# A change to a kernel

A Trainium2 kernel in raw Bass. Each change is traced through the code before it is run; then its result is given, and at the end why.

## The inputs

The reference program's inputs, by name, type and shape:

~~~text
r_x: float32 [1024, 2048]
ids: int32 [1024, 4]
tbl_0: float32 [10000, 4]
tbl_1: float32 [100000, 4]
tbl_2: float32 [10000, 4]
tbl_3: float32 [100000, 4]
W_top1: float32 [2560, 512]
b_top1: float32 [512]
W_top2: float32 [512, 256]
b_top2: float32 [256]
W_top3: float32 [256, 1]
L0_rec_er_W1: float32 [2048, 2048]
L0_rec_er_b1: float32 [2048]
L0_rec_er_g1: float32 [2048]
L0_rec_er_be1: float32 [2048]
L0_rec_er_W2: float32 [2048, 2048]
L0_rec_er_b2: float32 [2048]
L0_rec_ei_W1: float32 [2048, 2048]
L0_rec_ei_b1: float32 [2048]
L0_rec_ei_g1: float32 [2048]
L0_rec_ei_be1: float32 [2048]
L0_rec_ei_W2: float32 [2048, 2048]
L0_rec_ei_b2: float32 [2048]
L0_rec_Wq_r: float32 [512, 512]
L0_rec_bq_r: float32 [512]
L0_rec_Wq_i: float32 [512, 512]
L0_rec_bq_i: float32 [512]
L0_rec_Wk_r: float32 [512, 512]
L0_rec_bk_r: float32 [512]
L0_rec_Wk_i: float32 [512, 512]
L0_rec_bk_i: float32 [512]
L0_rec_Wv_r: float32 [512, 512]
L0_rec_bv_r: float32 [512]
L0_rec_Wv_i: float32 [512, 512]
L0_rec_bv_i: float32 [512]
L0_rec_Wo_r: float32 [512, 512]
L0_rec_bo_r: float32 [512]
L0_rec_Wo_i: float32 [512, 512]
L0_rec_bo_i: float32 [512]
L0_rec_int_Wr: float32 [4, 512, 512]
L0_rec_int_Wi: float32 [4, 512, 512]
L0_rec_meas_Mr: float32 [512, 512]
L0_rec_meas_Mi: float32 [512, 512]
L0_rec_post_W: float32 [512, 512]
L0_rec_post_b: float32 [512]
L0_rec_post_g: float32 [512]
L0_rec_post_be: float32 [512]
~~~

## The kernel

This version passes the check below. Parts that the changes do not touch are left out, as marked.

~~~python
from contextlib import ExitStack
import concourse.bass as bass
from concourse import mybir
F32 = mybir.dt.float32
F32R = mybir.dt.float32r
I32 = mybir.dt.int32
U32 = mybir.dt.uint32
ALU = mybir.AluOpType
ACT = mybir.ActivationFunctionType
AX_X = mybir.AxisListType.X
P = 128
BATCH, IN, HID, D, N, OUT, HEADS, TOP2 = 1024, 2048, 2048, 512, 4, 512, 8, 256
HD = D // HEADS
# ... lines 14 to 20 stand in the diff
    CH = 4
    G_S1R, G_TOP, G_S1I, G_S2R, G_S2I, GROUPS = 0, 4, 5, 9, 13, 17
    PAIRS = GROUPS * SLOTS
# ... lines 24 to 30 stand in the diff
        w_hi, w_lo = sb("w_hi", [P, 2, 2, 512], F32R), sb("w_lo", [P, 2, 2, 512], F32R)
        staged = sb("staged", [P, 2, 2, BH])
        scratch = sb("scratch", [P, 2, BH])
        colsum, rstd = sb("colsum", [P, BH]), sb("rstd", [P, BH])
        cols = sb("enc_columns", [P, 2, 4, KT])
        mean_w, eps = sb("mean_w", [P, P]), sb("eps", [P, 1])
        zeros = sb("zeros", [P, BH])
# ... lines 38 to 43 stand in the diff
        xhi_ready, xlo_ready = sem("xhi_ready"), sem("xlo_ready")
        acc_done, drained = sem("acc_done"), sem("drained")
        summed, stats_made = sem("summed"), sem("stats_made")
        centred, squared = sem("centred"), sem("squared")
# ... lines 48 to 52 left out
        block = ctx.enter_context(nc.Block())
        SUMS = 4 * (1 + KT)
        def pair(half, g, s):
            return half * PAIRS + g * SLOTS + s
# ... lines 57 to 72 left out
        def norm2(g, s):
            e = int(g in (G_S2R + 3, G_S2I))
            if g in (G_S1I, G_S2R + 3) and s >= 2:
                return e, range(2 * s - 4, 2 * s - 2)
            if g in (G_S1I + 1, G_S2I) and s < 2:
                return e, range(12 + 2 * s, 14 + 2 * s)
            return e, ()
        @block.sync
# ... lines 81 to 86 stand in the diff
                    sp.wait_ge(drained, unit(half, g, c) + 5)
                    u = c % 2
                    if isinstance(g, int) and g == G_TOP:
                        dst = dram["top_x"][c, :, bass.ts(half, BH)]
                        sp.dma_start(dst, staged[:, u, 0, :]).then_inc(sent[u], 16)
                    else:
                        dst = dram["s"][(g - G_S2R) * CH + c][:, :, bass.ts(half, BH)]
                        sp.dma_start(dst.rearrange("a p b -> p a b"), staged[:, u, :, :]).then_inc(sent[u], 16)
            def group(half, g, before):
# ... lines 96 to 106 stand in the diff
                def run(first, last):
                    before = kind(first - 1) if first else None
                    if first == last:
                        group(half, first, before)
                    else:
                        with nc.sync.Fori(first, last + 1) as g:
                            group(half, g, before)
                schedule(run)
                out(half, GROUPS - 1)
            for u in range(2):
# ... lines 117 to 122 stand in the diff
                for c in range(CH):
                    if c < CH - 1:
                        act.wait_ge(acc_done, (half * GROUPS + g) * (CH - 1) + c + 1)
                    else:
                        act.wait_ge(pairs_used, pair(half, g, SLOTS - 1) + 3)
                    if what == "top":
                        act.wait_ge(sent[c % 2], 16 * (sends(half, g, c) + 1))
                        nc.scalar.activation(staged[:, c % 2, 0, :], acc[:, c, :], ACT.Copy).then_inc(drained, 1)
                    elif what == "s2r" or what == "s2i":
                        e = int(what == "s2i")
                        col = (g - (G_S2I if e else G_S2R)) * CH + c
                        act.wait_ge(sent[c % 2], 16 * (sends(half, g, c) + 1))
                        nc.scalar.activation(staged[:, c % 2, 0, :].bitcast(F32R), acc[:, c, :], ACT.Identity,
                                             bias=cols[:, e, 3, bass.ds(col, 1)]).then_inc(shi_ready, 1)
                    else:
# ... lines 138 to 141 left out
                        nc.scalar.activation(z[:, bass.ds(col, 1), :], acc[:, c:c + 1, :], ACT.Identity,
                                             bias=cols[:, e, 0, bass.ds(col, 1)]).then_inc(drained, 1)
            def group(half, g, before):
                for s in range(SLOTS):
                    u = s % 2
# ... lines 147 to 153 stand in the diff
                        drain(half, g - 1, before)
                    if not isinstance(g, int):
                        continue
                    e, chunks = norm1(g, s)
                    for i in chunks:
                        act.wait_ge(centred, half * 32 + e * KT + i + 1)
                        if i >= 2:
                            act.wait_ge(summed, half * SUMS + (2 * e + 1) * (1 + KT) + i)
                        nc.scalar.activation(scratch[:, i % 2, :], z[:, i, :], ACT.Square).then_inc(squared, 1)
# ... lines 163 to 166 left out
                    e, chunks = norm2(g, s)
                    for i in chunks:
                        act.wait_ge(scaled, half * 32 + e * KT + i + 1)
                        nc.scalar.activation(z[:, i, :], z[:, i, :], ACT.Gelu, bias=cols[:, e, 2, i:i + 1],
                                             scale=cols[:, e, 1, i:i + 1]).then_inc(gelued, 1)
                    for i in chunks:
                        act.wait_ge(gelued, half * 32 + e * KT + i + 1)
                        nc.scalar.activation(h_hi[:, i, :], z[:, i, :], ACT.Copy).then_inc(hhi_ready, 1)
            def what(g):
                return {0: "s1r", 4: "top", 5: "s1i", 9: "s2r", 13: "s2i"}[max(b for b in (0, 4, 5, 9, 13) if b <= g)]
            with nc.scalar.Fori(0, HALVES) as half:
# ... lines 178 to 181 left out
                    else:
                        with nc.scalar.Fori(first, last + 1) as g:
                            group(half, g, before)
                schedule(run)
# ... lines 186 to 206 stand in the diff
                    if s == 0 and before:
                        drain(half, g - 1, before)
                    if not isinstance(g, int):
                        continue
                    e, chunks = norm1(g, s)
                    if chunks and s == 2:
                        dve.wait_ge(stats_made, half * 4 + 2 * e + 2)
                    for i in chunks:
                        nc.vector.tensor_tensor(z[:, i, :], z[:, i, :], stat[:, :], ALU.subtract).then_inc(centred, 1)
# ... lines 216 to 219 left out
                    e, chunks = norm2(g, s)
                    for i in chunks:
                        dve.wait_ge(hhi_ready, half * 32 + e * KT + i + 1)
                        nc.vector.tensor_tensor(h_lo[:, i, :], z[:, i, :], h_hi[:, i, :].bitcast(F32),
                                                ALU.subtract).then_inc(hlo_ready, 1)
            def drain(half, g, what):
# ... lines 226 to 228 left out
                for c in range(CH):
                    col = (g - (G_S2I if e else G_S2R)) * CH + c
                    dve.wait_ge(shi_ready, half * 32 + (g - G_S2R) * CH + c + 1)
                    nc.vector.scalar_tensor_tensor(
                        staged[:, c % 2, 1, :].bitcast(F32R), acc[:, c, :], cols[:, e, 3, bass.ds(col, 1)],
                        staged[:, c % 2, 0, :], ALU.add, ALU.subtract).then_inc(drained, 1)
# ... lines 235 to 244 left out
                schedule(run)
                drain(half, GROUPS - 1, "s2i")
        @block.gpsimd
        def _(pool):
# ... lines 249 to 255 stand in the diff
            with nc.gpsimd.Fori(0, HALVES) as half:
                for e, g0 in ((0, G_S1R), (1, G_S1I)):
                    clear(half, 2 * e)
                    with nc.gpsimd.Fori(0, 4) as q:
                        for c in range(CH):
                            pool.wait_ge(drained, half * (GROUPS * CH) + g0 * CH + q * CH + c + 5)
                            add(half, 2 * e, q * CH + c, z[:, bass.ds(q * CH + c, 1), :])
                    clear(half, 2 * e + 1)
                    with nc.gpsimd.Fori(0, KT // 2) as q:
                        for u in range(2):
                            pool.wait_ge(squared, half * 32 + e * KT + q * 2 + u + 1)
                            add(half, 2 * e + 1, q * 2 + u, scratch[:, u, :])
                    with nc.gpsimd.Fori(0, KT) as i:
                        pool.wait_ge(rstd_made, half * 2 + e + 1)
                        nc.gpsimd.tensor_tensor(z[:, bass.ds(i, 1), :], z[:, bass.ds(i, 1), :],
                                                rstd[:, :].unsqueeze(1), ALU.mult).then_inc(scaled, 1)
        @block.tensor
        def _(pe):
# ... lines 274 to 276 left out
            def statistic(half, n):
                pe.wait_ge(summed, half * SUMS + (n + 1) * (1 + KT))
                nc.tensor.matmul(stat[:, :], mean_w[:, :], colsum[:, :], start=True, stop=True).then_inc(stats_made, 1)
            sums_at = {(G_TOP, 1): 0, (G_S1I, 0): 1, (G_S2R, 1): 2, (G_S2R + 3, 0): 3}
            def group(half, g, moving):
                a_hi, a_lo = moving
                for s in range(SLOTS):
                    pe.wait_ge(lo_ready, pair(half, g, s) + 3)
                    if isinstance(g, int) and g == G_S1R:
                        pe.wait_ge(xlo_ready, half * SLOTS + s + 2)
                    if isinstance(g, int) and g == G_S2R and s == 0:
                        pe.wait_ge(hlo_ready, half * 32 + KT)
                    if isinstance(g, int) and g == G_S2I:
                        pe.wait_ge(hlo_ready, half * 32 + KT + 2 * s + 2)
                    for c in range(CH):
                        if s == 0:
                            pe.wait_ge(drained, unit(half, g, c) + 1)
                        for kk in range(2):
                            k = 2 * s + kk
                            for n, (a, b) in enumerate(((w_hi, a_hi), (w_hi, a_lo), (w_lo, a_hi))):
                                last = nc.tensor.matmul(acc[:, c, :], a[:, s % 2, kk, c * P:(c + 1) * P], b[:, k, :],
                                                        start=(k == 0 and n == 0), stop=(k == KT - 1 and n == 2))
                        if s == SLOTS - 1 and c < CH - 1:
                            last.then_inc(acc_done, 1)
                    last.then_inc(pairs_used, 1)
                    if isinstance(g, int) and (g, s) in sums_at:
                        statistic(half, sums_at[g, s])
            with nc.tensor.Fori(0, HALVES) as half:
                def run(first, last):
                    moving = (x_hi, x_lo) if first < G_S2R else (h_hi, h_lo)
                    if first == last:
                        group(half, first, moving)
                    else:
# ... lines 310 to 319 stand in the diff
def scores(nc, sem, dram, w_proj, bias_rows, w_hi, w_lo, w_soft):
    with ExitStack() as ctx:
        def sb(name, shape, dt=F32):
            return ctx.enter_context(nc.sbuf_tensor(name, shape, dt))
        MATS = 4
        UNITS = 2 * N * 2
        RING = 4
        bias = sb("qk_bias", [P, MATS, D])
        s_in = sb("qk_s", [P, RING, CK, 2, P], F32R)
        qk = sb("qk", [P, 2, 2, 2, N, D])
        mixed = sb("qk_mixed", [P, 2, N, D])
        prod = sb("qk_prod", [P, 3, N, D])
        dots = [w_soft] + [sb(f"qk_dots{i}", [P, TILES, N * N * HEADS]) for i in (1, 2)]
        tiny = sb("qk_tiny", [P, 1])
        ps = ctx.enter_context(nc.psum_tensor("qk_ps", [P, 8, D], F32))
        w_landed, bias_landed = [sem(f"qk_w_landed{i}") for i in range(MATS)], sem("qk_bias_landed")
        w_hi_made, w_lo_made = sem("qk_w_hi_made"), sem("qk_w_lo_made")
# ... lines 337 to 339 left out
        mixes = sem("qk_mixes")
        pooled, reduced = sem("qk_pooled"), sem("qk_reduced")
        own_product, own_reduced = sem("qk_own_product"), sem("qk_own_reduced")
# ... lines 343 to 349 stand in the diff
            with fori(1, TILES // 2) as q:
                run(2 * q, 0)
                run(2 * q + 1, 1)
            run(TILES, 0)
            run(TILES + 1, 1)
        def live(t, u, lag):
# ... lines 356 to 367 stand in the diff
                    for e in range(2):
                        i = 2 * n + e
                        sp.wait_ge(s_used, t * 2 * N + i + 1)
                        src = dram["s"][(e * N + n) * CK:(e * N + n + 1) * CK, :, :, bass.ts(t, P)]
                        for c in range(CK):
                            sp.dma_start(s_in[:, i % RING, c, :, :].bitcast(F32),
# ... lines 374 to 389 stand in the diff
            act.wait_ge(soft, 9)
            nc.scalar.activation(w_soft[:, :, :], w_soft[:, :, :], ACT.Exp).then_inc(acted, 1)
        @block.tensor
        def _(pe):
            pe.sem_inc(s_used, RING)
            with nc.tensor.Fori(0, TILES) as t:
                for n in range(N):
                    for e in range(2):
                        i = 2 * n + e
# ... lines 399 to 405 stand in the diff
                                for a, b in ((0, w_hi), (1, w_hi), (0, w_lo)):
                                    last = nc.tensor.matmul(ps[:, u % 8, :], s_in[:, i % RING, c, a, :],
                                                            b[:, mat(j, e), c, :], start=(k == 0), stop=(k == 3 * CK - 1))
                                    k += 1
                            last.then_inc(s_used if j else made, 1)
        @block.vector
        def _(dve):
            dve.sem_inc(evicted, 8)
# ... lines 414 to 423 stand in the diff
                n, e = i // 2, i % 2
# ... lines 425 to 432 stand in the diff
                if what == 1:
                    if n == 0:
                        dve.wait_ge(mixes, t * 2 + 2)
                    dve.wait_ge(own_reduced, t * N + n + 1)
                    nc.vector.tensor_tensor(prod[:, 2, :, :], mixed[:, 0, n:n + 1, :].broadcast_to([P, N, D]),
# ... lines 438 to 444 left out
                W = N * HEADS
                nc.vector.tensor_reduce(
                    dots[kind][:, bass.ds(t, 1), n * W:(n + 1) * W].rearrange("p t w -> p (t w)"),
                    prod[:, kind, :, :].rearrange("p m (h d) -> p (m h) d", d=HD), AX_X,
                    ALU.add).then_inc(own_reduced if kind == 2 else reduced, 1)
            def stage(t, par):
                for u in range(UNITS):
                    if live(t, u, 0):
                        evict(t, par, u)
                    if live(t, u, LAG):
                        v = (u - LAG) % UNITS
# ... lines 456 to 463 stand in the diff
            def link(ins):
                steps[0] += 1
                ins.then_inc(soft, 1)
# ... lines 467 to 471 left out
            link(nc.vector.tensor_tensor(c, c, a, ALU.subtract))
            link(nc.vector.tensor_tensor(c, c, b, ALU.add))
            link(nc.vector.tensor_tensor(a, a, b, ALU.add))
            link(nc.vector.tensor_tensor(c, c, c, ALU.mult))
            link(nc.vector.tensor_tensor(a, a, a, ALU.mult))
            link(nc.vector.tensor_tensor(a, a, c, ALU.add))
# ... lines 478 to 485 left out
            nc.vector.tensor_tensor(flat, flat, spread, ALU.subtract).then_inc(soft, 1)
# ... lines 487 to 492 left out
        def _(pool):
            def work(t, par):
                def product(n, e):
                    pool.wait_ge(reduced, t * 2 * N + n * 2 + e + 1)
                    nc.gpsimd.tensor_tensor(prod[:, e, :, :],
                                            qk[:, par, 0, e, n:n + 1, :].broadcast_to([P, N, D]),
                                            qk[:, par, 1, e, :, :], ALU.mult).then_inc(pooled, 1)
# ... lines 500 to 502 left out
                for j, op in ((0, ALU.add), (1, ALU.subtract)):
                    if not (isinstance(t, int) and t == 0):
                        pool.wait_ge(own_product, t * N)
                    nc.gpsimd.tensor_tensor(mixed[:, j, :, :], qk[:, par, j, 0, :, :], qk[:, par, j, 1, :, :], op).then_inc(mixes, 1)
# ... lines 507 to 515 left out
def attend(nc, sem, dram, bias_rows, out_cols, identity, w_hi, w_lo, w_soft):
    with ExitStack() as ctx:
        def sb(name, shape, dt=F32):
            return ctx.enter_context(nc.sbuf_tensor(name, shape, dt))
        UNITS = 2 * N
        RING = 4
# ... lines 522 to 544 left out
        MIX, TURN, OUT, OUT_LO = UNITS, UNITS + 1, UNITS + N + 1, UNITS + N + 2
# ... lines 546 to 560 left out
        def _(sp):
            for u in range(2):
                sp.sem_inc(sent[u], 16)
            sp.dma_start(bias[:, :, :], bias_rows[4:6, :].unsqueeze(0).broadcast_to([P, 2, D])).then_inc(consts_landed, 16)
            sp.dma_start(o_bias[:, :, :], out_cols).then_inc(consts_landed, 16)
            sp.dma_start(ident[:, :], identity).then_inc(consts_landed, 16)
            with nc.sync.Fori(0, TILES) as t:
                for u in range(UNITS):
                    sp.wait_ge(v_made, t * UNITS + u + 1)
                    for c in range(CK):
                        src = dram["s"][u * CK + c][:, :, bass.ts(t, P)]
                        sp.dma_start(s_in[:, u % RING, c, :, :].bitcast(F32),
                                     src.rearrange("a p b -> p a b")).then_inc(s_landed[u % RING], 16)
        @block.scalar
        def _(act):
            act.wait_ge(consts_landed, 48)
            def stage(t, par):
                for u in range(UNITS):
# ... lines 579 to 584 left out
                    if live(t, u, TURN):
                        x, w = (t - 1) * UNITS + u - 1, (u - 1) % UNITS
                        act.wait_ge(turned, x + 3)
                        nc.scalar.activation(m_hi[:, w // N, :, w % N, :], ps_t[:, w % 2, :, :],
                                             ACT.Copy).then_inc(t_hi, 1)
# ... lines 590 to 599 left out
        def _(pe):
# ... lines 601 to 636 left out
        def _(dve):
# ... lines 638 to 642 left out
            def stage(t, par):
                for u in range(UNITS):
                    if live(t, u, OUT_LO):
                        piece, before, tile, e, c = piece_of(t, u, OUT_LO)
                        dve.wait_ge(o_hi, piece + 1)
                        nc.vector.scalar_tensor_tensor(
                            staged[:, c % 2, 1, :, :].bitcast(F32R), ps_o[:, c % 2, :, :], o_bias[:, e, c:c + 1],
                            staged[:, c % 2, 0, :, :], ALU.add, ALU.subtract).then_inc(o_lo, 1)
                    if live(t, u, 0) and u == 0:
                        nc.vector.tensor_copy(w_tile[:, par:par + 1, :], w_soft[:, bass.ds(t, 1), :]).then_inc(w_picked, 1)
                    if live(t, u, MIX):
                        x = (t - 1) * UNITS + u
                        dve.wait_ge(pooled, x + 1)
                        nc.vector.tensor_tensor(prod[:, u % 2, 0:2, :], prod[:, u % 2, 0:2, :], prod[:, u % 2, 2:4, :],
                                                ALU.add).then_inc(halved, 1)
                    if live(t, u, 0):
                        dve.wait_ge(v_made, t * UNITS + u + 1 + RING)
                        nc.vector.tensor_tensor(v[:, par, u // N, u % N, :], ps_v[:, u % 4, :], bias[:, u // N, :],
                                                ALU.add).then_inc(evicted, 1)
                    if live(t, u, MIX):
                        dve.wait_ge(turned, x + 1)
                        dve.wait_ge(halved, x + 1)
                        nc.vector.tensor_tensor(mixed[:, u % 2, :], prod[:, u % 2, 0, :], prod[:, u % 2, 1, :],
                                                ALU.add).then_inc(mixes, 1)
                    if live(t, u, TURN):
                        x, w = (t - 1) * UNITS + u - 1, (u - 1) % UNITS
                        dve.wait_ge(t_hi, x + 1)
                        nc.vector.tensor_tensor(m_lo[:, w // N, :, w % N, :], ps_t[:, w % 2, :, :],
                                                m_hi[:, w // N, :, w % N, :].bitcast(F32),
                                                ALU.subtract).then_inc(t_lo, 1)
            stages(nc.vector.Fori, stage)
        @block.gpsimd
        def _(pool):
# ... lines 676 to 689 left out
def superpose(nc, sem, dram, w_int, ids_t, tables, identity):
    with ExitStack() as ctx:
        def sb(name, shape, dt=F32):
            return ctx.enter_context(nc.sbuf_tensor(name, shape, dt))
        MATS, RING, Q = 2 * N, 4, 4
        w_hi = sb("int_w_hi", [P, MATS, CK, D], F32R)
        w_lo = sb("int_w_lo", [P, MATS, CK, D], F32R)
        a_in = sb("a_in", [P, RING, 2, 2, P], F32R)
        ri = sb("ri", [P, 2, 2, N, D])
        raw = ri[:, :, :, :, :].rearrange("p x e n d -> p (x e) n d")
        sq = sb("sq", [P, 2, 2, N, P])
# ... lines 701 to 716 left out
        w_landed = [sem(f"int_w_landed{i}") for i in range(4)]
        w_hi_made, w_lo_made = sem("int_w_hi_made"), sem("int_w_lo_made")
# ... lines 719 to 757 left out
        def _(sp):
            for u in range(2):
                sp.sem_inc(sent[u], 16)
            for m in range(4):
                sp.dma_start(raw[:, m, :, :], w_int[m, :, :, :].rearrange("c p o -> p c o")).then_inc(w_landed[m], 16)
            sp.dma_start(ident[:, :], identity).then_inc(consts_landed, 16)
            with nc.sync.Fori(0, TILES) as t:
                for i in range(4 * N):
                    n, e, cp = i // 4, i // 2 % 2, i % 2
                    sp.wait_ge(a_used, t * 4 * N + i + 1)
                    for cc in range(2):
                        src = dram["attn"][e, 2 * cp + cc][:, :, n, bass.ts(t, P)]
                        sp.dma_start(a_in[:, i % RING, cc, :, :].bitcast(F32),
                                     src.rearrange("a p b -> p a b")).then_inc(a_landed[i % RING], 16)
        @block.gpsimd
        def _(pool):
# ... lines 774 to 776 left out
            for t in range(TILES):
                for i in range(N):
                    nc.gpsimd.indirect_dma_start(
                        strength[:, t, i, :], None, tables[i],
                        bass.IndirectOffsetOnAxis(ap=ids[:, t, i:i + 1].bitcast(U32), axis=0)).then_inc(gathered, 16)
            def magnitude(t, par, p):
                k, tile, tp, q = quarter(t, par, p, 0)
                pool.wait_ge(squares, k + 1)
                nc.gpsimd.tensor_tensor(sq[:, q % 2, 0, :, :], sq[:, q % 2, 0, :, :], sq[:, q % 2, 1, :, :],
                                        ALU.add).then_inc(mags, 1)
            def units_of(t, par, p):
# ... lines 788 to 790 left out
                for e in range(2):
                    nc.gpsimd.tensor_tensor(unit[:, q % 2, e, :, :], ri[:, tp, e, :, q * P:(q + 1) * P],
                                            sq[:, q % 2, 1, :, :], ALU.mult).then_inc(units, 1)
# ... lines 794 to 819 left out
        def _(act):
# ... lines 821 to 902 left out
        def _(pe):
# ... lines 904 to 941 left out
        def _(dve):
# ... lines 943 to 956 left out
            def invert(t, par, p):
# ... lines 958 to 966 left out
                nc.vector.tensor_scalar(there[:, :, :], sq[:, b, 0, :, :], 0.0, None, ALU.is_gt).then_inc(present, 1)
            def pick(tile):
# ... lines 969 to 971 left out
                nc.vector.tensor_reduce(st_sum[:, :], st[:, :, :].rearrange("p i j -> p j i"), AX_X,
                                        ALU.add).then_inc(picked, 1)
                dve.wait_ge(picked, 2 * tile + 2)
            def pair(t, par, p):
# ... lines 976 to 984 left out
                nc.vector.tensor_tensor(d[:, :, :], d[:, :, :], d_part[:, :, :], ALU.add).then_inc(d_steps, 1)
                dve.wait_ge(d_steps, k * 2 + 1)
                nc.vector.tensor_tensor(d[:, :, :], d[:, :, :], d_there[:, :, :], ALU.subtract).then_inc(d_steps, 1)
            def mix(t, par, p):
                k, tile, tp, q = quarter(t, par, p, MIX)
                for x in range(1, N - 1):
                    for j in range(N):
# ... lines 992 to 996 left out
                        nc.vector.scalar_tensor_tensor(out, d[:, PAIR[i, j], :], st[:, i, j:j + 1], out, ALU.mult,
                                                       ALU.add).then_inc(c_made if x == N - 2 and j == N - 1 else mixing, 1)
            def total(t, par, p, half):
# ... lines 1000 to 1004 left out
                nc.vector.tensor_tensor(u[:, :, 0:2, :], u[:, :, 0:2, :], u[:, :, 2:4, :], ALU.add).then_inc(folded, 1)
                dve.wait_ge(folded, k + 1)
                nc.vector.tensor_tensor(sup[:, tp, :, q * P:(q + 1) * P], u[:, :, 0, :], u[:, :, 1, :],
                                        ALU.add).then_inc(quarters, 1)
            def sum_squares(tile, par):
# ... lines 1010 to 1018 left out
                nc.vector.tensor_tensor(norm[:, 0:1], norm[:, 0:1], norm[:, 1:2], ALU.add).then_inc(power, 1)
# ... lines 1020 to 1049 left out
def towers(nc, sem, dram, w_tail, w_top2, w_top3, tail_cols, y):
    with ExitStack() as ctx:
        def sb(name, shape, dt=F32):
            return ctx.enter_context(nc.sbuf_tensor(name, shape, dt))
        HALVES, BH = 2, BATCH // 2
# ... lines 1055 to 1057 left out
        w_hi, w_lo = sb("tail_w_hi", [P, 3, CK, D], F32R), sb("tail_w_lo", [P, 3, CK, D], F32R)
# ... lines 1059 to 1061 left out
        x_hi = sb("tail_x_hi", [P, HALVES, 2 * CK, BH], F32R)
        x_lo = sb("tail_x_lo", [P, HALVES, 2 * CK, BH], F32R)
# ... lines 1064 to 1086 left out
        def _(sp):
            sp.dma_start(cols[:, :, :], tail_cols).then_inc(s["tail_cols_landed"], 16)
            sp.dma_start(w3[:, :], w_top3).then_inc(s["tail_cols_landed"], 16)
            for m in range(2):
                sp.dma_start(w_raw[:, m, :, :], w_tail[m].rearrange("c p o -> p c o")).then_inc(wt_landed[m], 16)
                if m == 0:
                    sp.dma_start(rows[:, :, :], dram["sup"][:, :, 0:BH].rearrange("c p b -> p c b")).then_inc(s["sup_landed"], 16)
            sp.wait_ge(s["xs_lo"], 1)
            sp.dma_start(rows[:, :, :], dram["sup"][:, :, BH:].rearrange("c p b -> p c b")).then_inc(s["sup_landed"], 16)
            for m in range(2, 5):
                sp.wait_ge(s["wt_lo"], m - 1)
                src = w_top2 if m == 4 else w_tail[m]
                sp.dma_start(w_raw[:, m % 2, :, 0:width(m)], src.rearrange("c p o -> p c o")).then_inc(wt_landed[m % 2], 16)
# ... lines 1100 to 1103 left out
            for h in range(HALVES):
                sp.wait_ge(s["y_copied"], h + 1)
                sp.dma_start(y[:, h * BH:(h + 1) * BH], y_sb[:, h, :]).then_inc(s["y_sent"], 16)
            sp.wait_ge(s["y_sent"], 16 * HALVES)
        @block.tensor
        def _(pe):
# ... lines 1110 to 1143 left out
            for i in range(UNITS):
# ... lines 1145 to 1149 left out
                products(ps[:, 4 + i % 2, :], 0, 0, (x_hi, x_lo), c, h).then_inc(s["t1_made"], 1)
            for i in range(2 * HALVES):
# ... lines 1152 to 1157 left out
                products(ps[:, 6 + i % 2, :], 1, CK, (x_hi, x_lo), c, h).then_inc(s["t2_made"], 1)
# ... lines 1159 to 1170 left out
        def _(act):
            def split_w(m):
# ... lines 1173 to 1176 left out
                nc.scalar.activation(w_hi[:, PLACE[m], :, 0:w], w_raw[:, m % 2, :, 0:w], ACT.Copy).then_inc(s["wt_hi"], 1)
            def split_x(h):
                act.wait_ge(s["sup_landed"], 16 * (h + 1))
                nc.scalar.activation(x_hi[:, h, :, :], rows[:, :, :], ACT.Copy).then_inc(s["xs_hi"], 1)
            split_w(0), split_x(0), split_w(1), split_x(1), split_w(2)
            def copy(i):
# ... lines 1183 to 1185 left out
                nc.scalar.activation(real[:, i % 2, :], ps[:, 3 * (i % 2), :], ACT.Copy).then_inc(s["m_copied"], 1)
# ... lines 1187 to 1190 left out
            def root(i):
# ... lines 1192 to 1194 left out
                nc.scalar.activation(amp_hi[:, i // CK, i % CK, :], real[:, i % 2, :], ACT.Copy).then_inc(s["m_hi"], 1)
# ... lines 1196 to 1220 left out
            def split_z(i):
                h, c = unit(i)
                act.wait_ge(s["p_gelu"], i + 1)
                nc.scalar.activation(z_hi[:, h, c, :], post_out[:, h, c, :], ACT.Copy).then_inc(s["z_hi"], 1)
# ... lines 1225 to 1229 left out
            def split_t(i):
                h, c = unit(i)
                act.wait_ge(s["t1_relu"], i + 1)
                nc.scalar.activation(t1_hi[:, h, c, :], top_x[:, h, c, :], ACT.Copy).then_inc(s["t1_hi"], 1)
# ... lines 1234 to 1239 left out
            for h in range(HALVES):
                act.wait_ge(s["t3_made"], h + 1)
                nc.scalar.activation(y_sb[:, h, :], ps[0:1, h, :], ACT.Copy).then_inc(s["y_copied"], 1)
        @block.vector
        def _(dve):
            nc.vector.memset(mean_w[:, :], 1.0 / OUT).then_inc(s["tail_consts"], 1)
            nc.vector.memset(eps[:, :], EPS).then_inc(s["tail_consts"], 1)
            def minus(out, a, b, done):
                nc.vector.tensor_tensor(out, a, b.bitcast(F32), ALU.subtract).then_inc(s[done], 1)
# ... lines 1249 to 1256 left out
            for i in range(UNITS):
                b = 3 * (i % 2)
                dve.wait_ge(s["m_copied"], i + 1)
                nc.vector.tensor_tensor(real[:, i % 2, :], real[:, i % 2, :], ps[:, b + 1, :], ALU.subtract).then_inc(s["m_real"], 1)
                dve.wait_ge(s["m_squared"], i + 1)
                nc.vector.tensor_tensor(real[:, i % 2, :], real[:, i % 2, :], imag[:, i % 2, :], ALU.add).then_inc(s["m_power"], 1)
# ... lines 1263 to 1265 left out
            def summed(i, src, name):
# ... lines 1267 to 1276 left out
            for h in range(HALVES):
                dve.wait_ge(s["stat1"], h + 1)
                for c in range(CK):
                    nc.vector.tensor_tensor(post_out[:, h, c, :], post_out[:, h, c, :], ps[:, h, :],
                                            ALU.subtract).then_inc(s["p_centred"], 1)
# ... lines 1282 to 1296 left out
            def add_x(i):
                h, c = unit(i)
                dve.wait_ge(s["t1_made"], i + 1)
                nc.vector.tensor_tensor(top_x[:, h, c, :], top_x[:, h, c, :], ps[:, 4 + i % 2, :], ALU.add).then_inc(s["t1_sum"], 1)
# ... lines 1301 to 1305 left out
def tower(nc, a, y):
    with ExitStack() as ctx:
        def sem(name):
            return ctx.enter_context(nc.semaphore(name))
        def scratch(name, shape):
            return nc.dram_tensor(name, shape, F32, kind="Internal").ap()
        dram = {
            "s": scratch("encoded", [2 * N * CK, 2, P, BATCH]),
            "top_x": scratch("top_x", [CK, P, BATCH]),
# ... lines 1315 to 1322 stand in the diff
    L = {k[len("L0_rec_"):]: np.asarray(v) for k, v in i.items() if k.startswith("L0_rec_")}
    top1, top2, top3 = (np.asarray(i[f"W_top{n}"]) for n in (1, 2, 3))
    def stream(w):
        return w.reshape(w.shape[0] // (2 * P), 2, P, w.shape[1] // 512, 512).transpose(3, 0, 2, 1, 4)
    def chunks(w):
        return w.reshape(w.shape[0] // P, P, w.shape[1])
# ... lines 1329 to 1340 stand in the diff
        "w_int": np.stack([chunks(L[f"int_W{e}"][n].T) for n in range(N) for e in "ri"]),
        "ids_t": np.asarray(i["ids"]).reshape(TILES, P, N).transpose(1, 0, 2),
        "w_tail": np.stack([chunks(w) for w in (L["meas_Mr"].T, L["meas_Mi"].T, L["post_W"].T, top1[:OUT])]),
        "w_top2": chunks(top2),
        "w_top3": columns(top3.reshape(-1)),
        "tail_cols": np.stack([columns(v) for v in (L["post_b"], L["post_g"], L["post_be"], np.asarray(i["b_top1"]), b_top2)], 1),
    }
    out.update({f"tbl_{n}": np.asarray(i[f"tbl_{n}"]) for n in range(N)})
    return {k: np.ascontiguousarray(v) for k, v in out.items()}
def kernel(**inputs):
    import numpy as np
# ... lines 1352 to 1360 left out
~~~

## The check

Each version is built for the chip and then run in the instruction-level simulator with its race detector on. The run must end, and the outputs must be finite and agree with the reference within bounds. A version can fail by a data race, a semaphore race, a deadlock, NaN or inf, wrong values, a read of memory that it has not written, or a refusal by the build. The simulator fills memory that was never written with NaN and refuses most reads of bytes that still belong to an earlier tile. The race detector takes semaphore waits and drains, with what follows from them, as order. Queue order serves between TensorE's matmuls and transposes, except in the row-tile case below; on another engine it does not order a compute instruction's write after an earlier compute instruction's read, whatever the distance. It also counts as data races, when nothing orders them, two engines on one PSUM bank and 32-partition quadrant, reads included; two matmuls from different row tiles of one tiling mode into one bank and quadrant; and two Pool instructions in which different Q7 cores both read or both write the same 16 partitions, the cores being counted from each operand's start partition. A wait on an engine's compute instruction covers its earlier compute instructions. Most reads of SBUF or PSUM bytes last written under another tensor's name are refused, padding included.

## Change 1, to the kernel above

~~~diff
--- before.py
+++ after.py
@@ -14,7 +14,7 @@
 CK = D // P
 TILES = BATCH // P
 EPS = 1e-5
-def encoders(nc, sem, dram, w_stream, x_t, enc_cols):
+def encoders(nc, sem, dram, w_stream, x_stream, enc_cols, x_hi, x_lo):
     KT = IN // P
     SLOTS = KT // 2
     HALVES, BH = 2, BATCH // 2
@@ -24,7 +24,6 @@
     with ExitStack() as ctx:
         def sb(name, shape, dt=F32):
             return ctx.enter_context(nc.sbuf_tensor(name, shape, dt))
-        x_hi, x_lo = sb("x_hi", [P, KT, BH], F32R), sb("x_lo", [P, KT, BH], F32R)
         h_hi, h_lo = sb("h_hi", [P, KT, BH], F32R), sb("h_lo", [P, KT, BH], F32R)
         z = sb("z", [P, KT, BH])
         w_raw = sb("w_raw", [P, 2, 2, 512])
@@ -38,6 +37,7 @@
         acc = ctx.enter_context(nc.psum_tensor("acc", [P, CH, 512], F32))
         stat = ctx.enter_context(nc.psum_tensor("stat", [P, 512], F32))
         raw_landed = [sem("raw_landed0"), sem("raw_landed1")]
+        x_first = [sem("x_first0"), sem("x_first1")]
         x_landed, cols_landed, consts = sem("x_landed"), sem("cols_landed"), sem("p1_consts")
         hi_ready, lo_ready = sem("w_hi_ready"), sem("w_lo_ready")
         pairs_used = sem("pairs_used")
@@ -81,6 +81,8 @@
         def _(sp):
             sp.sem_inc(sent[0], 16)
             sp.sem_inc(sent[1], 16)
+            for s in range(SLOTS):
+                sp.dma_start(z[:, 2 * s:2 * s + 2, :], x_stream[s, :, :, :]).then_inc(x_first[s % 2], 16)
             sp.dma_start(cols[:, :, :, :], enc_cols).then_inc(cols_landed, 16)
             def out(half, g):
                 for c in range(CH):
@@ -96,11 +98,12 @@
                 for s in range(SLOTS):
                     sp.wait_ge(lo_ready, pair(half, g, s) + 1)
                     sp.dma_start(w_raw[:, s % 2, :, :], w_stream[g * SLOTS + s, :, :, :]).then_inc(raw_landed[s % 2], 16)
-                    if isinstance(g, int) and g == 0:
-                        sp.wait_ge(xlo_ready, half * SLOTS + s + 1)
-                        sp.dma_start(scratch[:, :, :],
-                                     x_t[2 * s:2 * s + 2, :, bass.ts(half, BH)].rearrange("k p b -> p k b")
-                                     ).then_inc(x_landed, 16)
+                    if isinstance(g, int) and g == G_S2I:
+                        if s == 0:
+                            sp.wait_ge(summed, half * SUMS + SUMS)
+                        sp.wait_ge(xlo_ready, (half + 1) * SLOTS + s + 1)
+                        sp.dma_start(scratch[:, :, :], x_stream[bass.ds((half + 1) * SLOTS + s, 1), :, :, :].rearrange(
+                            "s p k b -> p (s k) b")).then_inc(x_landed, 16)
                     if s == 2 and before in ("top", "s2"):
                         out(half, g - 1)
             with nc.sync.Fori(0, HALVES) as half:
@@ -117,6 +120,9 @@
                 sp.wait_ge(sent[u], 16 * (18 * HALVES + 1))
         @block.scalar
         def _(act):
+            for s in range(SLOTS):
+                act.wait_ge(x_first[s % 2], 16 * (s // 2 + 1))
+                nc.scalar.activation(x_hi[:, 2 * s:2 * s + 2, :], z[:, 2 * s:2 * s + 2, :], ACT.Copy).then_inc(xhi_ready, 1)
             act.wait_ge(cols_landed, 16)
             act.wait_ge(consts, 3)
             def drain(half, g, what):
@@ -147,7 +153,7 @@
                     act.wait_ge(raw_landed[u], 16 * (half * (PAIRS // 2) + g * (SLOTS // 2) + s // 2 + 1))
                     act.wait_ge(pairs_used, pair(half, g, s) + 1)
                     nc.scalar.activation(w_hi[:, u, :, :], w_raw[:, u, :, :], ACT.Copy).then_inc(hi_ready, 1)
-                    if isinstance(g, int) and g == 0:
+                    if isinstance(g, int) and g == G_S2I:
                         act.wait_ge(x_landed, 16 * (half * SLOTS + s + 1))
                         nc.scalar.activation(x_hi[:, 2 * s:2 * s + 2, :], scratch[:, :, :], ACT.Copy).then_inc(xhi_ready, 1)
                     if s == 0 and before:
@@ -186,21 +192,25 @@
                 drain(half, GROUPS - 1, "s2i")
         @block.vector
         def _(dve):
-            dve.wait_ge(cols_landed, 16)
             dve.sem_inc(lo_ready, 2)
             dve.sem_inc(xlo_ready, 1)
             dve.sem_inc(drained, CH)
             nc.vector.memset(mean_w[:, :], 1.0 / HID).then_inc(consts, 1)
             nc.vector.memset(eps[:, :], EPS).then_inc(consts, 1)
             nc.vector.memset(zeros[:, :], 0.0).then_inc(consts, 1)
+            for s in range(SLOTS):
+                dve.wait_ge(xhi_ready, s + 1)
+                nc.vector.tensor_tensor(x_lo[:, 2 * s:2 * s + 2, :], z[:, 2 * s:2 * s + 2, :],
+                                        x_hi[:, 2 * s:2 * s + 2, :].bitcast(F32), ALU.subtract).then_inc(xlo_ready, 1)
+            dve.wait_ge(cols_landed, 16)
             def group(half, g, before):
                 for s in range(SLOTS):
                     u = s % 2
                     dve.wait_ge(hi_ready, pair(half, g, s) + 1)
                     nc.vector.tensor_tensor(w_lo[:, u, :, :], w_raw[:, u, :, :], w_hi[:, u, :, :].bitcast(F32),
                                             ALU.subtract).then_inc(lo_ready, 1)
-                    if isinstance(g, int) and g == 0:
-                        dve.wait_ge(xhi_ready, half * SLOTS + s + 1)
+                    if isinstance(g, int) and g == G_S2I:
+                        dve.wait_ge(xhi_ready, (half + 1) * SLOTS + s + 1)
                         nc.vector.tensor_tensor(x_lo[:, 2 * s:2 * s + 2, :], scratch[:, :, :],
                                                 x_hi[:, 2 * s:2 * s + 2, :].bitcast(F32),
                                                 ALU.subtract).then_inc(xlo_ready, 1)
@@ -249,7 +259,7 @@
             def clear(half, n):
                 pool.wait_ge(stats_made, half * 4 + n + 1)
                 nc.gpsimd.tensor_tensor(colsum[:, :], zeros[:, :], zeros[:, :], ALU.add).then_inc(summed, 1)
-            def add(half, n, i, src, sq=None):
+            def add(half, n, i, src):
                 pool.wait_ge(summed, half * SUMS + n * (1 + KT) + i + 1)
                 nc.gpsimd.tensor_tensor(colsum[:, :], colsum[:, :], src, ALU.add).then_inc(summed, 1)
             pool.wait_ge(consts, 3)
@@ -310,10 +320,8 @@
                         with nc.tensor.Fori(first, last + 1) as g:
                             group(half, g, moving)
                 schedule(run)
-def attention(nc, sem, dram, w_proj, bias_rows, out_cols, identity):
+def attention(nc, sem, dram, w_proj, bias_rows, out_cols, identity, w_hi, w_lo):
     with ExitStack() as ctx:
-        w_hi = ctx.enter_context(nc.sbuf_tensor("proj_w_hi", [P, 4, CK, D], F32R))
-        w_lo = ctx.enter_context(nc.sbuf_tensor("proj_w_lo", [P, 4, CK, D], F32R))
         w_soft = ctx.enter_context(nc.sbuf_tensor("w_soft", [P, TILES, N * N * HEADS], F32))
         scores(nc, sem, dram, w_proj, bias_rows, w_hi, w_lo, w_soft)
         attend(nc, sem, dram, bias_rows, out_cols, identity, w_hi, w_lo, w_soft)
@@ -343,7 +351,6 @@
         soft, acted = sem("qk_soft"), sem("qk_acted")
         block = ctx.enter_context(nc.Block())
         LAG = UNITS + 3
-        ORDER = (0, 2, 1, 3)
         def stages(fori, run):
             run(0, 0)
             run(1, 1)
@@ -356,12 +363,10 @@
             return not isinstance(t, int) or 0 <= t * UNITS + u - lag < TILES * UNITS
         def mat(j, e):
             return 2 * j + e
-        def raw(par, m):
-            return qk[:, par, m // 2, m % 2, :, :]
+        def raw(m):
+            return qk[:, 0, m // 2, m % 2, :, :]
         @block.sync
         def _(sp):
-            for m in ORDER:
-                sp.dma_start(raw(1, m), w_proj[m, :, :, :].rearrange("c p o -> p c o")).then_inc(w_landed[m], 16)
             sp.dma_start(bias[:, :, :], bias_rows[0:MATS, :].unsqueeze(0).broadcast_to([P, MATS, D])).then_inc(bias_landed, 16)
             with nc.sync.Fori(0, TILES) as t:
                 for n in range(N):
@@ -374,16 +379,13 @@
                                          src[c].rearrange("a p b -> p a b")).then_inc(s_landed[i % RING], 16)
             sp.wait_ge(pooled, (TILES - 1) * 2 * N)
             for m in range(MATS):
-                sp.dma_start(raw(0, m), w_proj[MATS + m, :, :, :].rearrange("c p o -> p c o")).then_inc(w_landed[m], 16)
+                sp.dma_start(raw(m), w_proj[m, :, :, :].rearrange("c p o -> p c o")).then_inc(w_landed[m], 16)
         @block.scalar
         def _(act):
-            for m in ORDER:
-                act.wait_ge(w_landed[m], 16)
-                nc.scalar.activation(w_hi[:, m, :, :], raw(1, m), ACT.Copy).then_inc(w_hi_made, 1)
             act.wait_ge(s_used, RING + TILES * 2 * N)
             for m in range(MATS):
-                act.wait_ge(w_landed[m], 32)
-                nc.scalar.activation(w_hi[:, m, :, :], raw(0, m), ACT.Copy).then_inc(w_hi_made, 1)
+                act.wait_ge(w_landed[m], 16)
+                nc.scalar.activation(w_hi[:, m, :, :], raw(m), ACT.Copy).then_inc(w_hi_made, 1)
             act.wait_ge(soft, 7)
             nc.scalar.activation(w_soft[:, :, :], w_soft[:, :, :], ACT.Sqrt, bias=tiny[:, :],
                                  scale=1.0 / HD).then_inc(acted, 1)
@@ -399,7 +401,6 @@
                         pe.wait_ge(s_landed[i % RING], 16 * CK * (t * 2 + i // RING + 1))
                         for j in range(2):
                             u = 2 * i + j
-                            pe.wait_ge(w_lo_made, ORDER.index(mat(j, e)) + 1)
                             pe.wait_ge(evicted, t * UNITS + u + 1)
                             k = 0
                             for c in range(CK):
@@ -414,10 +415,6 @@
             dve.sem_inc(reduced, 2)
             dve.sem_inc(own_reduced, 1)
             nc.vector.memset(tiny[:, :], 1e-8 / HD)
-            for i, m in enumerate(ORDER):
-                dve.wait_ge(w_hi_made, i + 1)
-                nc.vector.tensor_tensor(w_lo[:, m, :, :], raw(1, m), w_hi[:, m, :, :].bitcast(F32),
-                                        ALU.subtract).then_inc(w_lo_made, 1)
             dve.wait_ge(bias_landed, 16)
             def evict(t, par, u):
                 i, j = u // 2, u % 2
@@ -425,8 +422,6 @@
                 dve.wait_ge(s_used if j else made, t * 2 * N + i + 1 + (RING if j else 0))
                 if u == 0 and not (isinstance(t, int) and t < 2):
                     dve.wait_ge(pooled, (t - 1) * 2 * N)
-                if isinstance(t, int) and t == 1 and u == 0:
-                    dve.wait_ge(w_lo_made, MATS)
                 nc.vector.tensor_tensor(qk[:, par, j, e, n, :], ps[:, u % 8, :], bias[:, mat(j, e), :],
                                         ALU.add).then_inc(evicted, 1)
             def dot(t, n, what):
@@ -456,8 +451,8 @@
                         dot(t - 1 if u >= LAG - UNITS else t - 2, v // 4, v % 4)
                     if isinstance(t, int) and t == TILES and u % 4 == 3:
                         m = u // 4
-                        dve.wait_ge(w_hi_made, MATS + m + 1)
-                        nc.vector.tensor_tensor(w_lo[:, m, :, :], raw(0, m), w_hi[:, m, :, :].bitcast(F32),
+                        dve.wait_ge(w_hi_made, m + 1)
+                        nc.vector.tensor_tensor(w_lo[:, m, :, :], raw(m), w_hi[:, m, :, :].bitcast(F32),
                                                 ALU.subtract).then_inc(w_lo_made, 1)
             stages(nc.vector.Fori, stage)
             steps = [0]
@@ -1315,8 +1310,11 @@
             "attn": scratch("attended", [2, CK, 2, P, N, BATCH]),
             "sup": scratch("superposed", [2 * CK, P, BATCH]),
         }
-        encoders(nc, sem, dram, a["w_stream"], a["x_t"], a["enc_cols"])
-        attention(nc, sem, dram, a["w_proj"], a["bias_rows"], a["out_cols"], a["identity"])
+        with nc.sbuf_tensor("moving_hi", [P, IN // P, 512], F32R) as x_hi, \
+                nc.sbuf_tensor("moving_lo", [P, IN // P, 512], F32R) as x_lo:
+            encoders(nc, sem, dram, a["w_stream"], a["x_stream"], a["enc_cols"], x_hi, x_lo)
+            w_hi, w_lo = (x[:, :, :].rearrange("p (m c) o -> p m c o", c=CK) for x in (x_hi, x_lo))
+            attention(nc, sem, dram, a["w_proj"], a["bias_rows"], a["out_cols"], a["identity"], w_hi, w_lo)
         superpose(nc, sem, dram, a["w_int"], a["ids_t"], [a[f"tbl_{i}"] for i in range(N)], a["identity"])
         towers(nc, sem, dram, a["w_tail"], a["w_top2"], a["w_top3"], a["tail_cols"], y)
 def lay_out(np, i):
@@ -1329,12 +1327,15 @@
     def columns(v):
         return v.reshape(-1, P).T
     w_stream = np.concatenate([stream(w) for w in (L["er_W1"].T, top1[OUT:], L["ei_W1"].T, L["er_W2"].T, L["ei_W2"].T)])
+    proj = np.stack([chunks(L[f"W{n}_{e}"].T) for n in "qkvo" for e in "ri"])
+    x_pairs = np.asarray(i["r_x"]).T.reshape(IN // (2 * P), 2, P, 2, 512)
     b_top2 = np.concatenate([np.asarray(i["b_top2"]), np.zeros(D - TOP2, np.float32)])
     out = {
         "w_stream": w_stream.reshape(-1, P, 2, 512),
-        "x_t": chunks(np.asarray(i["r_x"]).T),
+        "x_stream": np.concatenate([x_pairs.transpose(3, 0, 2, 1, 4).reshape(-1, P, 2, 512),
+                                    proj[:4].reshape(-1, 2, P, D).transpose(0, 2, 1, 3)]),
         "enc_cols": np.stack([np.stack([columns(L[e + n]) for n in ("_b1", "_g1", "_be1", "_b2")], 1) for e in ("er", "ei")], 1),
-        "w_proj": np.stack([chunks(L[f"W{n}_{e}"].T) for n in "qkvo" for e in "ri"]),
+        "w_proj": proj[4:],
         "bias_rows": np.stack([L[f"b{n}_{e}"] for n in "qkv" for e in "ri"]),
         "out_cols": np.stack([columns(L[f"bo_{e}"]) for e in "ri"], 1),
         "identity": np.eye(P, dtype=np.float32),
~~~

### Trace

1. The diff, hunk by hunk.
 - `encoders` takes `x_stream`, `x_hi`, `x_lo`; its own `x_hi`/`x_lo` go.
 - New semaphores `x_first[0..1]`.
 - SP prologue: eight DMAs into `z`, incrementing `x_first[s % 2]`.
 - SP group: the `scratch` loads move from g 0 to `G_S2I` (13), index `(half + 1) * SLOTS + s`, with a `summed` wait.
 - ACT and DVE prologues split `z` into `x_hi`/`x_lo`; their in-group splits move to g 13.
 - Pool `add` loses an unused argument.
 - `attention`/`scores` receive `w_hi`/`w_lo` and lose the first weight load, its splits and its waits; `raw` loses `par`.
 - `tower` allocates `moving_hi`/`moving_lo`; `lay_out` builds a 24-entry `x_stream` and `proj[4:]`.

2. Layout. `x_pairs` is (8, 2, P, 2, 512); `transpose(3,0,2,1,4)` gives (half, slot, P, pair, 512), hence 16 entries. `proj[:4]` is (4, 4, P, 512), giving 8 entries of (P, 2, 512). The indices used are s = 0..7, then 8..15 in half 0 and 16..23 in half 1, all in range. Chunk 2s + kk equals 4m + c, which matches `"p (m c) o -> p m c o"` with c = 4. The matrices are q r, q i, k r, k i, and `mat` is 2j + e. The layout agrees.

3. Space and names. `moving_hi` takes 16 × 512 × 4 = 32 KiB, as did both `x_hi` and `proj_w_hi` (4 × 4 × 512 × 4). Encoders and attention therefore hold what they held before. Attention reads bytes written under `moving_hi` through a view of that same tensor, so the name check is satisfied.

4. The prologue counts. `xlo_ready` starts at 1 and reaches 9. PE at g 0 needs `half * SLOTS + s + 2`: 2..9 in half 0 and 10..17 in half 1. DVE supplies 9 in the prologue and 17 after g 13 of half 0. `xhi_ready` is 8, then DVE needs (0 + 1) × 8 + 0 + 1 = 9, which the first ACT split at g 13 gives. The counts fit.

5. Is `z` overwritten early? ACT's first drain into `z` waits on PE completions at slot 7, and PE there has waited `xlo_ready` 9, so all DVE and ACT reads of `z` are complete. That chain closes it.

6. Can a prologue wait be met by the wrong DMA? SP runs `sp.dma_start(z[:, 2 * s:2 * s + 2, :], ...).then_inc(x_first[s % 2], 16)` for s = 0..7 with no wait between. `x_first[0]` thus gets 16 each from s = 0, 2, 4, 6, all possibly in flight together. ACT runs `act.wait_ge(x_first[s % 2], 16 * (s // 2 + 1))`: s = 0 wants 16, s = 2 wants 32, s = 6 wants 64.

7. The Trainium skill's DMA page states that each of up to 16 SDMA engines posts its own +1, that completion is not FIFO per issuing engine, and that two DMAs in flight on one semaphore can let the earlier wait pass before its data has landed. So 16 can come partly from s = 2 while some rows of s = 0 are missing. Only the last wait on each semaphore, 64, names the full set. The wait at 16 can be met by different increments, and ACT then reads `z[:, 0:2, :]` unordered with its DMA.

8. Does something else gate those DMAs? `raw_landed[s % 2]` is reused only after `sp.wait_ge(lo_ready, pair(half, g, s) + 1)`, so one DMA per semaphore is in flight there. `w_landed[m]` in `scores` has one semaphore per load. `s_landed` is awaited for the total of its 4 DMAs. The new loop has no such gate, so the suspicion stands.

9. `scratch` at g 13, half 0. `sp.wait_ge(summed, half * SUMS + SUMS)` needs 68 = 4 × 17, which includes Pool's last read of the squares. `statistic` 3 at (12, 0) waits for the same 68, so this does not stall. Between slots `xlo_ready` 9, 10, ... frees the single `scratch`, and `x_landed` has one DMA in flight. The next ACT squares come after `centred`, hence after DVE's last `x_lo`. Ordered.

10. The stale `x_hi` at g 13: PE reads `h_hi` there, and ACT's `pairs_used >= pair(half, 13, s) + 1` lies well after g 8, the last reader of x. No race.

11. Does g 13 progress? At s = 0, ACT splits w and x, then runs `drain(half, 12, ...)`. `staged` has two slots for four units: c = 2 waits on `sent[0]` for the send of c = 0 of group 12. The body of `sends` is left out, but the final `16 * (18 * HALVES + 1)` fits one count per send. DVE at s = 0 makes `x_lo`, then drains group 12, waiting on `shi_ready` through c = 3.

12. The send is `out(half, g - 1)` in SP at s = 2, placed after the new block. At s = 2 SP first meets `sp.wait_ge(xlo_ready, (half + 1) * SLOTS + s + 1)` = 8 + 3 = 11. The count is 9 after the prologue and 10 after DVE slot 0; the 11th comes from DVE slot 1. DVE is still inside slot 0's drain, waiting for ACT c = 2, which waits for `out`, which stands behind SP's wait. This is a cycle. The old block ran at g 0, where `before` is None, so no drain stood there.

13. The removed waits in `scores`: PE's `w_lo_made` and DVE's `w_lo_made, MATS` guarded splits now finished in encoders, whose block ends earlier. `w_hi_made` m + 1 and `w_landed` 16 match the reduced counts. Closed.

14. Weighing. Two faults remain: a cycle at g 13 of half 0, certain on every schedule that gets there, and eight prologue DMAs sharing two semaphores at the very start. The second is visible to a detector that takes only waits as order, since the s = 2 increment is unordered with the wait for 16, whatever the timing. It is met long before group 13. The forecast is a semaphore race at the `x_first` waits; a detector lenient towards one queue's DMAs would leave the hang.

Verdict before the run: it fails with a semaphore race (chance of passing: 3 in 100).

### Result

The version failed with a semaphore race.

~~~text
SemaphoreRace: Activation (I-970) waits for semaphore $102 x_first0 >= 16, which can be met by SP (I-54) (incremented it to 16) and also by SP (I-60) (incremented it to 64): on hardware the wait may pass after either.
~~~

## Trying a fix

Steps 6 and 7 found it: Activation's wait `x_first0 >= 16` (I-970) needs SP's I-54, yet I-60, which brings the count to 64, can also feed it. Each reuse must follow the earlier split. Step 12's cycle needs `out` ahead of SP's `xlo_ready` wait.

~~~diff
--- before.py
+++ after.py
@@ -83,4 +83,6 @@
             sp.sem_inc(sent[1], 16)
             for s in range(SLOTS):
+                if s >= 2:
+                    sp.wait_ge(xhi_ready, s - 1)
                 sp.dma_start(z[:, 2 * s:2 * s + 2, :], x_stream[s, :, :, :]).then_inc(x_first[s % 2], 16)
             sp.dma_start(cols[:, :, :, :], enc_cols).then_inc(cols_landed, 16)
@@ -99,4 +101,6 @@
                     sp.wait_ge(lo_ready, pair(half, g, s) + 1)
                     sp.dma_start(w_raw[:, s % 2, :, :], w_stream[g * SLOTS + s, :, :, :]).then_inc(raw_landed[s % 2], 16)
+                    if s == 2 and before in ("top", "s2"):
+                        out(half, g - 1)
                     if isinstance(g, int) and g == G_S2I:
                         if s == 0:
@@ -105,6 +109,4 @@
                         sp.dma_start(scratch[:, :, :], x_stream[bass.ds((half + 1) * SLOTS + s, 1), :, :, :].rearrange(
                             "s p k b -> p (s k) b")).then_inc(x_landed, 16)
-                    if s == 2 and before in ("top", "s2"):
-                        out(half, g - 1)
             with nc.sync.Fori(0, HALVES) as half:
                 def run(first, last):
~~~

Load s now follows split s - 2, so every later increment of its semaphore is ordered after the earlier wait; no semaphore is added. At group 13, `out` in slot 2 needs only drains that DVE's slot 0 and ACT's slot 0 can start, and both x loads before it are already free to run. The remaining risk is a wait or read in left-out lines, such as the body of `sends`, and a fault that the early stop hid. Chance of passing: 85 in 100.

The patched version passed the check.

The run confirms that the patched version passes the check; not run on a chip. The first hunk cures the race but gives up the overlap of eight loads: at most two are now in flight, and `cols` and the first `w_raw` load queue behind those waits. "Each reuse must follow the earlier split" is too strong: following the earlier load's landing would do. The move of `out` was not tested alone; the forecast leaves `sends` open.

## Why change 1 failed

The rule is the check's: a wait for a count may not be fillable by an increment ordered neither after that wait nor after the increments it counted. The DMA page says the same of slots: one semaphore per in-flight slot. Before the change SP's wait on `xlo_ready` kept one x load in flight on `x_landed`.

A chip could go wrong too: that page reports stale partitions on trn2 when two DMAs in flight share a semaphore. ACT could copy bytes of `z` that have not landed into `x_hi`. Not run on a chip.

The trace in hindsight. The forecast was right. Steps 6 and 7 decided it, and step 8 held: no gate stood between the loads.

The first run stopped at this fault, so the cycle of step 12 was never seen to hang. Its numbers recount: 9 after the prologue, 10 after slot 0, with SP asking for 11. The patched version does not have it, because `out(half, g - 1)` now stands before the `scratch` load at s = 2. Steps 11 and 12 leaned on `sends`, `kind` and `schedule`, whose bodies are left out. The passing run bears out the layout and counts of steps 2 and 4 in the simulator.

To carry over. When a load loop is hoisted into a prologue and loses the wait that kept one DMA in flight, count the DMAs per semaphore: a wait names its DMAs only if every further increment is ordered after that wait or after the increments that it counts. When a block with a wait moves to another group, check what stands behind it on that queue.
